# A change to a kernel

A Trainium2 kernel in Tile for eight cores. Each change is traced through the code before it is run; then its result is given, and at the end why.

## The inputs

From the reference program:

~~~python
kernel_name = 'mk_prb_d1_jaxref_r8_6be1d0'
_drawn_inputs = setup_float32
def setup_float32(seed: int=0):
    np.random.seed(seed)
    _w = jnp.asarray
    def _L0_attn_setup():
        import jax, jax.numpy as jnp
        import numpy as np
        import math
        HIDDEN = 128
        HEADS = 16
        HEAD_DIM = HIDDEN // HEADS
        B, S = (2, 256)
        def _xavier(key, shape):
            fan_in, fan_out = (shape[1], shape[0])
            limit = math.sqrt(6.0 / (fan_in + fan_out))
            return jax.random.uniform(key, shape, jnp.float32, -limit, limit)
        key = jax.random.key(0)
        ks = jax.random.split(key, 5)
        x = jax.random.normal(ks[0], (B, S, HIDDEN), jnp.float32)
        Wq = _xavier(ks[1], (HIDDEN, HIDDEN))
        Wk = _xavier(ks[2], (HIDDEN, HIDDEN))
        Wv = _xavier(ks[3], (HIDDEN, HIDDEN))
        Wo = _xavier(ks[4], (HIDDEN, HIDDEN))
        bq = jnp.zeros((HIDDEN,), jnp.float32)
        bk = jnp.zeros((HIDDEN,), jnp.float32)
        bv = jnp.zeros((HIDDEN,), jnp.float32)
        bo = jnp.zeros((HIDDEN,), jnp.float32)
        return {'x': x, 'Wq': Wq, 'bq': bq, 'Wk': Wk, 'bk': bk, 'Wv': Wv, 'bv': bv, 'Wo': Wo, 'bo': bo}
    _L0_attn_in = _L0_attn_setup()
    def _L0_ffn_setup():
        import jax, jax.numpy as jnp
        import numpy as np
        key = jax.random.key(0)
        k1, k2, k3 = jax.random.split(key, 3)
        B, T, D, E = (4, 256, 128, 8)
        x = jax.random.normal(k1, (B, T, D), dtype=jnp.float32)
        gate_w = jax.random.normal(k2, (E, D), dtype=jnp.float32) * (1.0 / np.sqrt(D))
        bound = float(np.sqrt(6.0 / (D + D)))
        We = jax.random.uniform(k3, (E, D, D), dtype=jnp.float32, minval=-bound, maxval=bound)
        return {'x': x, 'gate_w': gate_w, 'We': We}
    _L0_ffn_in = _L0_ffn_setup()
    _d = {'L0_attn_x': _L0_attn_in['x'], 'L0_attn_Wq': _L0_attn_in['Wq'], 'L0_attn_bq': _L0_attn_in['bq'], 'L0_attn_Wk': _L0_attn_in['Wk'], 'L0_attn_bk': _L0_attn_in['bk'], 'L0_attn_Wv': _L0_attn_in['Wv'], 'L0_attn_bv': _L0_attn_in['bv'], 'L0_attn_Wo': _L0_attn_in['Wo'], 'L0_attn_bo': _L0_attn_in['bo'], 'L0_ffn_gate_w': _L0_ffn_in['gate_w'], 'L0_ffn_We': _L0_ffn_in['We']}
    _x0 = _d['L0_attn_x']
    _d['L0_attn_x'] = jax.random.normal(jax.random.fold_in(jax.random.key(0), 1), (32, 256, 128), dtype=_x0.dtype)
    del _x0
    return _d
def setup_float32(seed=0):
    import zlib
    import numpy as np
    out = dict(_drawn_inputs(seed))
    spreads = {'L0_attn_bq': (0.0, 0.582),
     'L0_attn_bk': (0.0, 0.8),
     'L0_attn_bv': (0.0, 0.1),
     'L0_attn_bo': (0.0, 0.1)}
    factors = {}
    for name, (base, spread) in spreads.items():
        noise = np.random.default_rng([zlib.crc32(name.encode()), seed]).standard_normal(out[name].shape)
        drawn = base * np.exp(spread * noise) if base else spread * noise
        out[name] = jnp.asarray(drawn.astype(out[name].dtype))
    for name, factor in factors.items():
        out[name] = (out[name] * factor).astype(out[name].dtype)
    return out
def setup_inputs():
    return {k: jnp.asarray(v).astype(jnp.bfloat16) for k, v in setup_float32(0).items()}
~~~

## The kernel

This version passes the check below.

~~~python
import numpy as np
import ml_dtypes
from concourse import mybir
import concourse.bass as bass
from concourse.libnrt import (
    PhysicalAddress,
    get_dma_mask_from_physical,
    logical_to_physical_core_id,
)
BF = mybir.dt.bfloat16
F32 = mybir.dt.float32
AF = mybir.ActivationFunctionType
OP = mybir.AluOpType
AX = mybir.AxisListType
NEG = -1e30
def input_shard_spec():
    return {"L0_attn_x": (("core_a", "core_b", "hbm"), None, None)}
def bc(ap, axis, n):
    ap = ap.unsqueeze(axis)
    shape = list(ap.shape)
    shape[axis] = n
    return ap.to_broadcast(shape)
def constants():
    p = np.arange(128)
    ident = np.eye(128)
    r = p % 32
    col = np.arange(128)
    maskl = (r[:, None] == (col % 32)[None, :]).astype(np.float64)
    nat = 2 * (r % 16) + r // 16
    maskr = np.where(nat[:, None] > nat[None, 0:32], NEG, 0.0)
    kmask = ((p[:, None] % 32) // 8 == np.arange(128)[None, :] // 32).astype(np.float64)
    vmask = (p[:, None] // 32 == np.arange(4)[None, :]).astype(np.float64)
    selbo = np.zeros((128, 128))
    selbo[8, :] = 1.0
    ones = np.ones((128, 128))
    parts = dict(ident=ident, maskl=maskl, maskr=maskr, kmask=kmask,
                 vmask=vmask, selbo=selbo, ones=ones)
    off, o = {}, 0
    for k, v in parts.items():
        off[k] = (o, o + v.shape[1])
        o += v.shape[1]
    blob = np.concatenate(list(parts.values()), axis=1).astype(ml_dtypes.bfloat16)
    return blob, off
CHUNKS = [[0, 4], [1, 3], [2, 5, 6, 7]]
PIECES = {0: [(0, 128)], 1: [(32, 32), (64, 64)], 2: [(64, 64)], 3: [(96, 32)]}
def kernel(tc, ins, outs):
    nc = tc.nc
    x = ins["L0_attn_x"]
    out = outs[0]
    blob, off = constants()
    blob_d = nc.inline_tensor(blob.view(np.uint8), name="cblob").bitcast(BF)
    NB = blob.shape[1]
    scale = float(1.0 / np.sqrt(8.0))
    nc.scalar.preload_act_table_set("natural_log_exp_and_others")
    wscr = nc.dram_tensor("wscr", [64, 128], BF)
    with tc.sbuf_pool(name="sb", bufs=1) as sb, tc.sbuf_pool(name="eb", bufs=6) as eb, \
            tc.psum_pool(name="ps", bufs=1) as ps:
        def T(shape, dt, name):
            return sb.tile(shape, dt, name=name)
        xt = T([128, 4, 2, 128], BF, "xt")
        cb = T([128, NB], BF, "cb")
        rows = T([9, 128], BF, "rows")
        w4 = T([128, 4, 128], BF, "w4")
        we = T([128, 8, 128], BF, "we")
        C = {k: cb[:, a:b] for k, (a, b) in off.items()}
        bcol = T([128, 4], BF, "bcol")
        def xload(b0, b1):
            nc.sync.dma_start(out=xt[:, b0:b1].rearrange("p b t d -> p b (t d)"),
                              in_=x[b0:b1].rearrange("b (p t) d -> p b (t d)", t=2))
        def wload(i, n):
            nc.sync.dma_start(out=w4[:, i], in_=ins["L0_attn_" + n][:, :])
        def loads():
            for i, n in enumerate(["bq", "bk"]):
                nc.gpsimd.dma_start(out=bcol[:, i:i + 1], in_=ins["L0_attn_" + n][:].unsqueeze(1))
            xload(0, 1)
            nc.sync.dma_start(out=cb[:], in_=blob_d[:, :])
            wload(1, "Wk")
            wload(0, "Wq")
            xload(1, 4)
            wload(2, "Wv")
            nc.sync.dma_start(out=rows[0:8, :], in_=ins["L0_ffn_gate_w"][:, :])
            wload(3, "Wo")
            nc.sync.dma_start(out=we[:], in_=ins["L0_ffn_We"][:, :, :].rearrange("e d m -> d e m"))
            nc.gpsimd.dma_start(out=bcol[:, 2:3], in_=ins["L0_attn_bv"][:].unsqueeze(1))
            nc.gpsimd.dma_start(out=rows[8:9, :], in_=ins["L0_attn_bo"][:].unsqueeze(0))
        SA = ps.tile([128, 3, 512], F32, name="SA")
        SB = ps.tile([128, 2, 512], F32, name="SB")
        AVt = ps.tile([128, 512], F32, name="AV")
        AV = AVt[:, 0:288].rearrange("p (t s j e) -> p t s j e", t=2, s=4, j=4)
        MI = ps.tile([128, 512], F32, name="MI")
        FV = ps.tile([128, 512], F32, name="FV")
        MIb = MI[:].bitcast(BF).rearrange("p (a b) -> p a b", b=128)
        FVb = FV[:].bitcast(BF).rearrange("p (a b) -> p a b", b=128)
        SBb = SB[:].rearrange("p a b -> p (a b)").bitcast(BF).rearrange("p (a b) -> p a b", b=128)
        stats = T([128, 8, 6], F32, "stats")
        mv = T([128, 8, 2], F32, "mv")
        lnv = T([128, 8], F32, "lnv")
        rstd = T([128, 8], F32, "rstd")
        nm = T([128, 8], F32, "nm")
        epsc = T([128, 1], F32, "epsc")
        xn = T([128, 8, 128], BF, "xn")
        xT = T([128, 8, 128], BF, "xT")
        xnT = T([128, 4, 8, 2, 16], BF, "xnT")
        wT = T([128, 4, 128], BF, "wT")
        gT = T([128, 8], BF, "gT")
        gc = T([128, 8], F32, "gc")
        ghl = T([128, 16], BF, "ghl")
        bT = T([128, 4], F32, "bT")
        bqs = T([128, 1], F32, "bqs")
        bvb = T([128, 128], BF, "bvb")
        QT = T([128, 4, 256], BF, "QT")
        KT = T([128, 4, 8, 32], BF, "KT")
        Kz = T([128, 4, 8, 128], BF, "Kz")
        Vc = T([128, 4, 32, 9], BF, "Vc")
        Vx = T([128, 4, 32, 4, 9], BF, "Vx")
        vm = T([128, 4], F32, "vm")
        at = T([128, 4, 2, 128], BF, "at")
        attnT = T([128, 4, 256], BF, "attnT")
        rec = T([128, 4, 2, 16], F32, "rec")
        xc = T([128, 4, 256], F32, "xc")
        cbc = T([128, 128], F32, "cbc")
        wbt = T([128, 8, 8, 128], BF, "wbt")
        xs = T([128, 8, 8, 128], BF, "xs")
        yo = T([128, 4, 256], BF, "yo")
        recv = T([128, 8, 4, 256], BF, "recv")
        mm = nc.tensor.matmul
        def ln_bn(*bs):
            for b in bs:
                for t in range(2):
                    nc.vector.bn_stats(stats[:, 2 * b + t], xt[:, b, t])
        def ln_aggr(*bs):
            for b in bs:
                for t in range(2):
                    nc.vector.bn_aggr(mv[:, 2 * b + t], stats[:, 2 * b + t])
        def ln_rstd(b0, b1):
            s = slice(2 * b0, 2 * b1)
            nc.scalar.activation(lnv[:, s], mv[:, s, 1], AF.Ln, bias=epsc[:], scale=1.0)
            nc.scalar.activation(rstd[:, s], lnv[:, s], AF.Exp, scale=-0.5)
        def ln_xn(b):
            for i in (2 * b, 2 * b + 1):
                nc.vector.tensor_scalar(xn[:, i], xt[:, b, i % 2], mv[:, i, 0:1], rstd[:, i:i + 1],
                                        OP.subtract, OP.mult)
        def ln_xn_pool(b0, b1):
            sl = slice(2 * b0, 2 * b1)
            nc.gpsimd.tensor_scalar(nm[:, sl], mv[:, sl, 0], -1.0, 0.0, OP.mult, OP.add)
            for i in range(2 * b0, 2 * b1):
                nc.gpsimd.tensor_scalar(xn[:, i], xt[:, i // 2, i % 2], nm[:, i:i + 1], rstd[:, i:i + 1],
                                        OP.add, OP.mult)
        def x_t(b0, b1):
            for i in range(2 * (b1 - b0)):
                nc.tensor.transpose(FVb[:, i], xt[:, b0 + i // 2, i % 2], C["ident"])
        def x_ev(b0, b1):
            nc.scalar.activation(xT[:, 2 * b0:2 * b1], FVb[:, 0:2 * (b1 - b0)], AF.Copy)
        def xn_t(b):
            for t in range(2):
                nc.tensor.transpose(MIb[:, t], xn[:, 2 * b + t], C["ident"])
        def xn_ev(b):
            nc.vector.tensor_copy(xnT[:, b].rearrange("d k t p -> d t k p"),
                                  MIb[:, 0:2].rearrange("d t (k p) -> d t k p", p=16))
        def wtr(i, j):
            for k in range(i, j):
                nc.tensor.transpose(SBb[:, k], w4[:, k], C["ident"])
        def wev(i, j, eng=None):
            if eng is None:
                nc.scalar.activation(wT[:, i:j], SBb[:, i:j], AF.Copy)
            else:
                eng.tensor_copy(wT[:, i:j], SBb[:, i:j])
        def wo_t():
            nc.tensor.transpose(FVb[:, 0], w4[:, 3], C["ident"])
        def wo_ev():
            nc.vector.tensor_copy(wT[:, 3], FVb[:, 0])
        def bias():
            nc.vector.tensor_copy(bT[:, 0:2], bcol[:, 0:2])
            nc.vector.tensor_scalar(bqs[:], bT[:, 0:1], scale, None, OP.mult)
        def wgate_t():
            nc.tensor.transpose(FVb[:, 7, 0:8], rows[0:8, :], C["ident"][0:8, 0:8])
        def wgate_c():
            nc.vector.tensor_copy(gT[:], FVb[:, 7, 0:8])
        def wgate_m():
            mm(FV[:, 472:480], lhsT=C["ones"], rhs=gT[:], start=True, stop=True, skip_group_check=True)
        GD = [
            lambda: nc.vector.scalar_tensor_tensor(gc[:], FV[:, 472:480], -1.0 / 128.0, gT[:], OP.mult, OP.add),
            lambda: nc.vector.tensor_copy(ghl[:, 0:8], gc[:]),
            lambda: nc.vector.tensor_tensor(ghl[:, 8:16], gc[:], ghl[:, 0:8], OP.subtract),
        ]
        def qk_mm(b):
            r = xnT[:, b].rearrange("d k t p -> d (k t p)")
            mm(MI[:, 256:512], lhsT=wT[:, 1], rhs=r, start=True, stop=True)
            mm(MI[:, 0:256], lhsT=wT[:, 0], rhs=r, start=True, stop=True)
        def k_ev(b):
            nc.vector.tensor_scalar(KT[:, b].rearrange("d k p -> d (k p)"), MI[:, 256:512],
                                    bT[:, 1:2], None, OP.add)
        def q_ev(b):
            nc.scalar.activation(QT[:, b], MI[:, 0:256], AF.Identity, bias=bqs[:], scale=scale)
        def kz(b, ks, eng=None):
            o = Kz[:, b].rearrange("p k (j c) -> p k j c", j=4)
            km = C["kmask"].rearrange("p (j c) -> p j c", j=4)
            n = len(range(8)[ks])
            (eng or nc.vector).tensor_tensor(o[:, ks], bc(KT[:, b, ks], 2, 4), bc(km, 1, n), OP.mult)
        def v_ps(b):
            return AVt if b == 0 else MI
        def v_mm(b):
            P = v_ps(b)
            wv = wT[:, 2].rearrange("d (s j e) -> d j s e", s=4, j=4)
            for kb in range(8):
                l = xnT[:, b, kb].rearrange("d t p -> d (t p)")
                for j in range(4):
                    mm(P[32 * j:32 * j + 32, 32 * kb:32 * kb + 32], lhsT=l, rhs=wv[:, j],
                       start=(kb == 0), stop=(kb == 7), skip_group_check=True)
        def v_ev(b):
            nc.vector.tensor_copy(Vc[:, b, :, 0:8], v_ps(b)[:, 0:256].rearrange("p (a e) -> p a e", e=8))
        def v_x(b, nd):
            for j in range(4):
                eng = nc.vector if j < nd else nc.gpsimd
                eng.tensor_scalar(Vx[:, b, :, j], Vc[:, b], vm[:, j:j + 1], 1.0, OP.mult, OP.mult)
        def gates_mm():
            for i in range(8):
                for h in range(2):
                    mm(FV[:, 384 + 8 * i:392 + 8 * i], lhsT=xT[:, i], rhs=ghl[:, 8 * h:8 * h + 8],
                       start=(i == 0 and h == 0), stop=(h == 1), skip_group_check=True)
        z = FV[:, 384:448].rearrange("p (a e) -> p a e", e=8)
        top = T([128, 8, 8], F32, "top")
        dz = T([128, 8, 8], F32, "dz")
        sel = T([128, 8, 8], F32, "sel")
        ez = T([128, 8, 8], F32, "ez")
        sm = T([128, 8], F32, "sm")
        rs = T([128, 8], F32, "rs")
        wb = T([128, 8, 8], BF, "wb")
        wts = T([64, 128], BF, "wts")
        V = nc.vector
        def g_max():
            for i in range(8):
                V.max(top[:, i], z[:, i])
        G1 = [
            lambda: V.tensor_tensor(dz[:], z, bc(top[:, :, 0], 2, 8), OP.subtract),
            lambda: V.tensor_tensor(sel[:], z, bc(top[:, :, 1], 2, 8), OP.is_ge),
            lambda: V.tensor_tensor(dz[:], dz[:], bc(rstd[:], 2, 8), OP.mult),
        ]
        def g_exp():
            nc.scalar.activation(ez[:], dz[:], AF.Exp)
        G2 = [
            lambda: V.tensor_tensor(ez[:], ez[:], sel[:], OP.mult),
            lambda: V.tensor_reduce(sm[:], ez[:], AX.X, OP.add),
            lambda: V.reciprocal(rs[:], sm[:]),
            lambda: V.tensor_tensor(wb[:], ez[:], bc(rs[:], 2, 8), OP.mult),
        ]
        def wtrans():
            nc.tensor.transpose(FVb[0:64, 6], wb[:].rearrange("p a e -> p (a e)"), C["ident"])
        def wtrans_ev():
            V.tensor_copy(wts[:], FVb[0:64, 6])
            nc.sync.dma_start(out=wscr[:, :], in_=wts[:])
            for h in range(4):
                nc.sync.dma_start(
                    out=wbt[:, 2 * h:2 * h + 2].rearrange("p a e q -> p (a e q)"),
                    in_=wscr[16 * h:16 * h + 16, :].rearrange("a q -> (a q)").partition_broadcast(128))
        def xscale(i, eng=None):
            (eng or nc.vector).tensor_tensor(xs[:, i].rearrange("d e (k p) -> d e k p", p=16),
                                             bc(xnT[:, i // 2, :, i % 2], 1, 8),
                                             wbt[:, i].rearrange("d e (k p) -> d e k p", p=16), OP.mult)
        def resid():
            mm(FV[:, 256:384], lhsT=bvb[:], rhs=wT[:, 3], start=True, stop=False)
            mm(FV[:, 256:384], lhsT=C["selbo"][0:9, :], rhs=rows[:], start=False, stop=True)
        def bvb_():
            nc.vector.tensor_copy(bvb[:], bcol[:, 2:3].to_broadcast([128, 128]))
        def cbc_ev():
            nc.vector.tensor_copy(cbc[:], FV[:, 256:384])
        def resid_x(b):
            nc.gpsimd.tensor_tensor(xc[:, b].rearrange("p (t d) -> p t d", t=2), xt[:, b],
                                    bc(cbc[:], 1, 2), OP.add)
        def fill_mm(g, chunks):
            st = (SA, SB)[g % 2]
            m = len(chunks)
            os_ = [0] * m
            depth = max(len(CHUNKS[c]) for (_, c, _) in chunks)
            for n in range(depth):
                for i, (b, c, s) in enumerate(chunks):
                    if n >= len(CHUNKS[c]):
                        continue
                    kb = CHUNKS[c][n]
                    W = 256 - 32 * kb
                    R = slice(32 * s, 32 * s + 32)
                    mm(st[:, i, os_[i]:os_[i] + W], lhsT=Kz[R, b, kb], rhs=QT[R, b, 32 * kb:256],
                       start=(n == 0), stop=False, skip_group_check=True)
                for i, (b, c, s) in enumerate(chunks):
                    if n >= len(CHUNKS[c]):
                        continue
                    R = slice(32 * s, 32 * s + 32)
                    mm(st[:, i, os_[i]:os_[i] + 32], lhsT=C["maskl"][R, :], rhs=C["maskr"][R, :],
                       start=False, stop=True, skip_group_check=True)
                    os_[i] += 256 - 32 * CHUNKS[c][n]
            return None
        def fill_exp(g, chunks, es):
            st = (SA, SB)[g % 2]
            m = len(chunks)
            es[g] = eb.tile([128, 3, 384], BF, name="e")
            nc.scalar.activation(es[g][:, 0:m], st[:, 0:m, 0:384], AF.Exp)
        def av(chunk, ei):
            b, c, s = chunk
            o = 0
            for kb in CHUNKS[c]:
                for qb in range(kb, 8):
                    p0 = 32 * (qb % 4)
                    q = o + 32 * (qb - kb)
                    mm(AV[p0:p0 + 32, qb // 4, s], lhsT=ei[:, q:q + 32], rhs=Vx[:, b, 4 * kb + s],
                       start=(s == 0 and kb == 0 and qb < 4), stop=False, skip_group_check=True)
                o += 256 - 32 * kb
        def norm(b):
            a = AVt[:, 0:288].rearrange("p (t h e) -> p t h e", t=2, e=9)
            nc.vector.reciprocal(rec[:, b], a[:, :, :, 8])
            for t in range(2):
                nc.vector.tensor_tensor(at[:, b, t].rearrange("p (h e) -> p h e", e=8), a[:, t, :, 0:8],
                                        bc(rec[:, b, t], 2, 8), OP.mult)
        def attnt(b):
            for t in range(2):
                nc.tensor.transpose(MIb[:, t], at[:, b, t], C["ident"])
        def attn_ev(b):
            nc.vector.tensor_copy(attnT[:, b].rearrange("d (t k p) -> d k t p", t=2, p=16),
                                  MIb[:, 0:2].rearrange("d a (k t p) -> d (a k) t p", t=2, p=16))
        def ffn(b, ts=(0, 1)):
            for t in ts:
                i = 2 * b + t
                o = FV[:, 256 + 128 * t:384 + 128 * t]
                for e in range(8):
                    mm(o, lhsT=xs[:, i, e], rhs=we[:, e], start=(t == 0 and e == 0), stop=False,
                       skip_group_check=True)
        def wo(b):
            for t in range(2):
                o = FV[:, 256 + 128 * t:384 + 128 * t]
                mm(o, lhsT=attnT[:, b, 128 * t:128 * t + 128], rhs=wT[:, 3],
                   start=False, stop=True, skip_group_check=True)
        def yo_ev(b):
            nc.vector.tensor_tensor(yo[:, b], FV[:, 256:512], xc[:, b], OP.add)
        stream = [(b, c, s) for b in range(4) for c in range(3) for s in range(4)]
        fills, i = [], 0
        while i < 48:
            m = 3 if len(fills) % 2 == 0 else 2
            fills.append(stream[i:i + m])
            i += m
        es = {}
        hold = []
        left = [12] * 4
        def both(*fns):
            return list(fns)
        L = lambda f, *a: (lambda: f(*a))
        A8 = slice(0, 8)
        WARM = 6
        BG = {
            0: [L(v_mm, 0), L(xn_t, 1), L(wgate_m), L(ln_bn, 3), L(ln_aggr, 2, 3), L(v_ev, 0), GD[0], L(xn_ev, 1), GD[1],
                L(v_x, 0, 2), GD[2]],
            1: [L(ln_rstd, 2, 4), L(qk_mm, 1), L(gates_mm), L(k_ev, 1), L(g_max), L(kz, 1, A8)] + G1,
            2: [L(q_ev, 1), L(ln_xn_pool, 2, 4)],
            3: [L(g_exp), L(v_mm, 1), L(wo_t), G2[0], L(v_ev, 1), G2[1], L(wo_ev), G2[2], L(bvb_), G2[3], L(v_x, 1, 0)],
            4: [L(xn_t, 2), L(xn_ev, 2)],
            5: [L(wtrans), L(qk_mm, 2), L(wtrans_ev), L(k_ev, 2), L(kz, 2, A8), L(resid), L(cbc_ev), L(resid_x, 0)],
            6: [L(q_ev, 2), L(norm, 0)],
            7: [L(v_mm, 2), L(v_ev, 2), L(v_x, 2, 0), L(resid_x, 1)],
            8: [L(attnt, 0), L(attn_ev, 0)],
            9: [L(xn_t, 3), L(xn_ev, 3)],
            10: [L(qk_mm, 3), L(k_ev, 3), L(kz, 3, A8), L(xscale, 0), L(resid_x, 2)],
            11: [L(q_ev, 3), L(norm, 1), L(xscale, 1), L(xscale, 3, nc.gpsimd)],
            12: [L(v_mm, 3), L(ffn, 0, (0,)), L(v_ev, 3), L(v_x, 3, 2), L(xscale, 2)],
            13: [L(ffn, 0, (1,)), L(wo, 0), L(yo_ev, 0), L(attnt, 1), L(attn_ev, 1), L(xscale, 4)],
            14: [L(ffn, 1, (0,)), L(xscale, 5), L(resid_x, 3), L(xscale, 7, nc.gpsimd)],
            15: [L(ffn, 1, (1,)), L(wo, 1), L(yo_ev, 1), L(xscale, 6)],
            16: [L(norm, 2), L(ffn, 2, (0,))],
            17: [L(attnt, 2), L(attn_ev, 2), L(ffn, 2, (1,)), L(wo, 2), L(yo_ev, 2)],
            18: [L(ffn, 3, (0,)), L(ffn, 3, (1,))],
        }
        norm_at = {6: 0, 11: 1, 16: 2}
        def flush(normed):
            while hold:
                ch, ei = hold[0]
                if ch[0] > 0 and left[ch[0] - 1] == 0 and (ch[0] - 1) not in normed:
                    return
                hold.pop(0)
                av(ch, ei)
                left[ch[0]] -= 1
        with tc.manual_schedule():
            loads()
            nc.gpsimd.memset(epsc[:], 1e-5)
            nc.gpsimd.memset(Vc[:, :, :, 8:9], 1.0)
            nc.gpsimd.tensor_copy(vm[:], C["vmask"])
            outer = tc.collective(replica_groups=[list(range(8))], shared_outs=[recv[:]], sems=4)
            cc = outer.__enter__()
            dm = T([128, 512], BF, "dm")
            nc.vector.memset(dm[:], 0.5)
            for i in range(WARM):
                mm(AVt[:], lhsT=dm[:, 0:128], rhs=dm[:], start=True, stop=True)
            def warm(n):
                for _ in range(n):
                    mm(AVt[:, 288:512], lhsT=dm[:, 0:128], rhs=dm[:, 0:224], start=False, stop=True,
                       skip_group_check=True)
            ln_bn(0)
            ln_aggr(0)
            ln_rstd(0, 1)
            bias()
            x_t(0, 1)
            x_ev(0, 1)
            wtr(0, 2)
            wev(0, 2)
            ln_xn(0)
            xn_t(0)
            xn_ev(0)
            x_t(1, 4)
            x_ev(1, 4)
            qk_mm(0)
            warm(6)
            wgate_t()
            ln_bn(1)
            k_ev(0)
            q_ev(0)
            ln_aggr(1)
            kz(0, slice(0, 8, 4))
            ln_rstd(1, 2)
            wtr(2, 3)
            warm(3)
            fill_mm(0, fills[0])
            kz(0, slice(1, 4))
            wgate_c()
            kz(0, slice(5, 8), nc.gpsimd)
            ln_xn_pool(1, 2)
            wev(2, 3, nc.vector)
            ln_bn(2)
            for g, ch in enumerate(fills):
                fill_exp(g, ch, es)
                if g + 1 < len(fills):
                    fill_mm(g + 1, fills[g + 1])
                if g > 0:
                    hold.extend((c, es[g - 1][:, i]) for i, c in enumerate(fills[g - 1]))
                if g >= 2:
                    flush([b for gg, b in norm_at.items() if gg < g])
                for fn in BG.get(g, []):
                    fn()
                if g not in norm_at:
                    warm(4 if g < 2 else 2)
            hold.extend((c, es[len(fills) - 1][:, i]) for i, c in enumerate(fills[-1]))
            flush([0, 1, 2])
            norm(3)
            attnt(3)
            attn_ev(3)
            wo(3)
            yo_ev(3)
        if True:
            ov = out[:, :, :].rearrange("(r b) (p t) d -> p r b (t d)", b=4, t=2)
            for arm in tc.SwitchCoreId([mybir.EngineType.Pool, mybir.EngineType.SP], n=256):
                rank = arm.logical % 8
                me = logical_to_physical_core_id(arm.logical, arm.node_id_4)
                base = arm.logical - rank
                root = logical_to_physical_core_id(base, arm.node_id_4)
                pa = PhysicalAddress.from_phys(root, node_id=arm.node_id_4)
                if rank == 0:
                    masks = [get_dma_mask_from_physical(
                        logical_to_physical_core_id(base + r, arm.node_id_4), root) for r in range(1, 8)]
                    total = sum(bin(m).count("1") for m in masks)
                    cc.wait_entry_barrier(synchronizes=[recv[:]])
                    for b in range(4):
                        nc.sync.dma_start(out=ov[:, 0, b], in_=yo[:, b])
                        cc.wait_inc(cc.sems[b], total, acquire=[recv[:, 1:8, b]])
                        nc.sync.dma_start(out=ov[:, 1:8, b], in_=recv[:, 1:8, b])
                else:
                    mask = get_dma_mask_from_physical(me, root)
                    for b in range(4):
                        cc.remote_dma(recv[:, rank, b], yo[:, b], remote_sem=cc.sems[b], pid=pa.pnc,
                                      routing_id=pa.rid, dma_engine_mask=mask)
        outer.__exit__(None, None, None)
~~~

## The check

Each version is built for the chip and then run in the instruction-level simulator with its race detector on. The run must end, and the outputs must be finite and agree with the reference within bounds. A version can fail by a data race, a semaphore race, a deadlock, NaN or inf, wrong values, a read of memory that it has not written, or a refusal by the build. The simulator fills memory that was never written with NaN and refuses most reads of bytes that still belong to an earlier tile. Tile gives a tile its slot at its first write; tiles of one tag take their slots in the order in which the code first writes them, while other ready work may be reordered; a deadlock over slots is found when the kernel is built.

## Change 1, to the kernel above

~~~diff
--- before.py
+++ after.py
@@ -28,12 +28,15 @@
     maskl = (r[:, None] == (col % 32)[None, :]).astype(np.float64)
     nat = 2 * (r % 16) + r // 16
     maskr = np.where(nat[:, None] > nat[None, 0:32], NEG, 0.0)
+    maskp = np.zeros((128, 384))
+    for c in (0, 96, 160, 192, 288, 352):
+        maskp[:, c:c + 32] = maskr
     kmask = ((p[:, None] % 32) // 8 == np.arange(128)[None, :] // 32).astype(np.float64)
     vmask = (p[:, None] // 32 == np.arange(4)[None, :]).astype(np.float64)
     selbo = np.zeros((128, 128))
     selbo[8, :] = 1.0
     ones = np.ones((128, 128))
-    parts = dict(ident=ident, maskl=maskl, maskr=maskr, kmask=kmask,
+    parts = dict(ident=ident, maskl=maskl, maskr=maskr, maskp=maskp, kmask=kmask,
                  vmask=vmask, selbo=selbo, ones=ones)
     off, o = {}, 0
     for k, v in parts.items():
@@ -41,8 +44,12 @@
         o += v.shape[1]
     blob = np.concatenate(list(parts.values()), axis=1).astype(ml_dtypes.bfloat16)
     return blob, off
-CHUNKS = [[0, 4], [1, 3], [2, 5, 6, 7]]
-PIECES = {0: [(0, 128)], 1: [(32, 32), (64, 64)], 2: [(64, 64)], 3: [(96, 32)]}
+PARTS = [
+    [(0, 0, 0, 256), (256, 1, 128, 128)],
+    [(0, 2, 128, 128), (128, 3, 128, 128), (256, 4, 128, 128)],
+    [(0, 1, 32, 96), (96, 2, 64, 64), (160, 3, 96, 32), (192, 5, 160, 96), (288, 6, 192, 64), (352, 7, 224, 32)],
+]
+USES = [[(0, 0), (0, 1), (1, 1)], [(2, 1), (3, 1), (4, 1)], [(1, 0), (2, 0), (3, 0), (5, 1), (6, 1), (7, 1)]]
 def kernel(tc, ins, outs):
     nc = tc.nc
     x = ins["L0_attn_x"]
@@ -267,43 +274,59 @@
         def resid_x(b):
             nc.gpsimd.tensor_tensor(xc[:, b].rearrange("p (t d) -> p t d", t=2), xt[:, b],
                                     bc(cbc[:], 1, 2), OP.add)
+        ep = [sb.tile([128, 3, 2, 3, 128], BF, name=f"ep{i}") for i in range(3)]
         def fill_mm(g, chunks):
             st = (SA, SB)[g % 2]
-            m = len(chunks)
-            os_ = [0] * m
-            depth = max(len(CHUNKS[c]) for (_, c, _) in chunks)
+            depth = max(len(PARTS[c]) for (_, c, _) in chunks)
             for n in range(depth):
                 for i, (b, c, s) in enumerate(chunks):
-                    if n >= len(CHUNKS[c]):
+                    if n >= len(PARTS[c]):
                         continue
-                    kb = CHUNKS[c][n]
-                    W = 256 - 32 * kb
+                    o, kb, q, W = PARTS[c][n]
                     R = slice(32 * s, 32 * s + 32)
-                    mm(st[:, i, os_[i]:os_[i] + W], lhsT=Kz[R, b, kb], rhs=QT[R, b, 32 * kb:256],
+                    mm(st[:, i, o:o + W], lhsT=Kz[R, b, kb], rhs=QT[R, b, q:q + W],
                        start=(n == 0), stop=False, skip_group_check=True)
-                for i, (b, c, s) in enumerate(chunks):
-                    if n >= len(CHUNKS[c]):
-                        continue
-                    R = slice(32 * s, 32 * s + 32)
-                    mm(st[:, i, os_[i]:os_[i] + 32], lhsT=C["maskl"][R, :], rhs=C["maskr"][R, :],
-                       start=False, stop=True, skip_group_check=True)
-                    os_[i] += 256 - 32 * CHUNKS[c][n]
-            return None
+            for i, (b, c, s) in enumerate(chunks):
+                R = slice(32 * s, 32 * s + 32)
+                o, src = ((0, "maskr"), (256, "maskr"), (0, "maskp"))[c]
+                w = C[src].shape[1]
+                mm(st[:, i, o:o + w], lhsT=C["maskl"][R, :], rhs=C[src][R, :],
+                   start=False, stop=True, skip_group_check=True)
+        pcount = [0]
         def fill_exp(g, chunks, es):
             st = (SA, SB)[g % 2]
-            m = len(chunks)
-            es[g] = eb.tile([128, 3, 384], BF, name="e")
-            nc.scalar.activation(es[g][:, 0:m], st[:, 0:m, 0:384], AF.Exp)
-        def av(chunk, ei):
+            es[g] = []
+            nf = sum(1 for ch in chunks if ch[1] < 2)
+            i0 = 0
+            runs = []
+            for i, ch in enumerate(chunks):
+                kind = ch[1] == 2
+                if runs and runs[-1][0] == kind:
+                    runs[-1][2] = i + 1
+                else:
+                    runs.append([kind, i, i + 1])
+            for kind, a, z in runs:
+                if not kind:
+                    e = eb.tile([128, 3, 384], BF, name="e")
+                    nc.scalar.activation(e[:, 0:z - a], st[:, a:z, 0:384], AF.Exp)
+                    for i in range(a, z):
+                        es[g].append((chunks[i], [e[:, i - a, 128 * k:128 * k + 128] for k in range(3)]))
+                else:
+                    e = ep[pcount[0] % 3]
+                    pcount[0] += 1
+                    v = st[:, a:z, 0:384].rearrange("p c (t w) -> p c t w", t=2)
+                    o = 0
+                    for k in range(3):
+                        W = 96 - 32 * k
+                        nc.scalar.activation(e[:, 0:z - a, :, k, 128 - W:128], v[:, :, :, o:o + W], AF.Exp)
+                        o += W
+                    for i in range(a, z):
+                        es[g].append((chunks[i], [e[:, i - a, k // 3, k % 3] for k in range(6)]))
+        def av(chunk, ls):
             b, c, s = chunk
-            o = 0
-            for kb in CHUNKS[c]:
-                for qb in range(kb, 8):
-                    p0 = 32 * (qb % 4)
-                    q = o + 32 * (qb - kb)
-                    mm(AV[p0:p0 + 32, qb // 4, s], lhsT=ei[:, q:q + 32], rhs=Vx[:, b, 4 * kb + s],
-                       start=(s == 0 and kb == 0 and qb < 4), stop=False, skip_group_check=True)
-                o += 256 - 32 * kb
+            for (kb, t), l in zip(USES[c], ls):
+                mm(AV[:, t, s], lhsT=l, rhs=Vx[:, b, 4 * kb + s].rearrange("p j e -> p (j e)"),
+                   start=(s == 0 and kb == 0 and t == 0), stop=False, skip_group_check=True)
         def norm(b):
             a = AVt[:, 0:288].rearrange("p (t h e) -> p t h e", t=2, e=9)
             nc.vector.reciprocal(rec[:, b], a[:, :, :, 8])
@@ -348,23 +371,23 @@
             0: [L(v_mm, 0), L(xn_t, 1), L(wgate_m), L(ln_bn, 3), L(ln_aggr, 2, 3), L(v_ev, 0), GD[0], L(xn_ev, 1), GD[1],
                 L(v_x, 0, 2), GD[2]],
             1: [L(ln_rstd, 2, 4), L(qk_mm, 1), L(gates_mm), L(k_ev, 1), L(g_max), L(kz, 1, A8)] + G1,
-            2: [L(q_ev, 1), L(ln_xn_pool, 2, 4)],
-            3: [L(g_exp), L(v_mm, 1), L(wo_t), G2[0], L(v_ev, 1), G2[1], L(wo_ev), G2[2], L(bvb_), G2[3], L(v_x, 1, 0)],
+            2: [L(q_ev, 1), L(ln_xn_pool, 2, 4), L(wo_t)],
+            3: [L(g_exp), L(v_mm, 1), G2[0], L(v_ev, 1), G2[1], L(wo_ev), G2[2], L(bvb_), G2[3], L(v_x, 1, 0)],
             4: [L(xn_t, 2), L(xn_ev, 2)],
             5: [L(wtrans), L(qk_mm, 2), L(wtrans_ev), L(k_ev, 2), L(kz, 2, A8), L(resid), L(cbc_ev), L(resid_x, 0)],
             6: [L(q_ev, 2), L(norm, 0)],
             7: [L(v_mm, 2), L(v_ev, 2), L(v_x, 2, 0), L(resid_x, 1)],
             8: [L(attnt, 0), L(attn_ev, 0)],
-            9: [L(xn_t, 3), L(xn_ev, 3)],
-            10: [L(qk_mm, 3), L(k_ev, 3), L(kz, 3, A8), L(xscale, 0), L(resid_x, 2)],
-            11: [L(q_ev, 3), L(norm, 1), L(xscale, 1), L(xscale, 3, nc.gpsimd)],
-            12: [L(v_mm, 3), L(ffn, 0, (0,)), L(v_ev, 3), L(v_x, 3, 2), L(xscale, 2)],
-            13: [L(ffn, 0, (1,)), L(wo, 0), L(yo_ev, 0), L(attnt, 1), L(attn_ev, 1), L(xscale, 4)],
-            14: [L(ffn, 1, (0,)), L(xscale, 5), L(resid_x, 3), L(xscale, 7, nc.gpsimd)],
-            15: [L(ffn, 1, (1,)), L(wo, 1), L(yo_ev, 1), L(xscale, 6)],
-            16: [L(norm, 2), L(ffn, 2, (0,))],
-            17: [L(attnt, 2), L(attn_ev, 2), L(ffn, 2, (1,)), L(wo, 2), L(yo_ev, 2)],
-            18: [L(ffn, 3, (0,)), L(ffn, 3, (1,))],
+            9: [L(xn_t, 3), L(xn_ev, 3), L(xscale, 0)],
+            10: [L(qk_mm, 3), L(k_ev, 3), L(kz, 3, A8), L(xscale, 1), L(resid_x, 2)],
+            11: [L(q_ev, 3), L(norm, 1), L(ffn, 0, (0,)), L(xscale, 3, nc.gpsimd)],
+            12: [L(v_mm, 3), L(ffn, 0, (1,)), L(v_ev, 3), L(v_x, 3, 2), L(xscale, 2)],
+            13: [L(wo, 0), L(yo_ev, 0), L(attnt, 1), L(attn_ev, 1), L(xscale, 4)],
+            14: [L(ffn, 1, (0, 1)), L(xscale, 5), L(resid_x, 3), L(xscale, 7, nc.gpsimd)],
+            15: [L(wo, 1), L(yo_ev, 1), L(xscale, 6)],
+            16: [L(norm, 2), L(ffn, 2, (0, 1))],
+            17: [L(attnt, 2), L(attn_ev, 2)],
+            18: [L(wo, 2), L(yo_ev, 2), L(ffn, 3, (0, 1))],
         }
         norm_at = {6: 0, 11: 1, 16: 2}
         def flush(normed):
@@ -380,6 +403,8 @@
             nc.gpsimd.memset(epsc[:], 1e-5)
             nc.gpsimd.memset(Vc[:, :, :, 8:9], 1.0)
             nc.gpsimd.tensor_copy(vm[:], C["vmask"])
+            for t_ in ep:
+                nc.gpsimd.memset(t_[:], 0.0)
             outer = tc.collective(replica_groups=[list(range(8))], shared_outs=[recv[:]], sems=4)
             cc = outer.__enter__()
             dm = T([128, 512], BF, "dm")
@@ -426,14 +451,14 @@
                 if g + 1 < len(fills):
                     fill_mm(g + 1, fills[g + 1])
                 if g > 0:
-                    hold.extend((c, es[g - 1][:, i]) for i, c in enumerate(fills[g - 1]))
-                if g >= 2:
+                    hold.extend(es[g - 1])
+                if g >= 3:
                     flush([b for gg, b in norm_at.items() if gg < g])
                 for fn in BG.get(g, []):
                     fn()
                 if g not in norm_at:
-                    warm(4 if g < 2 else 2)
-            hold.extend((c, es[len(fills) - 1][:, i]) for i, c in enumerate(fills[-1]))
+                    warm(2 if g < 2 else 0)
+            hold.extend(es[len(fills) - 1])
             flush([0, 1, 2])
             norm(3)
             attnt(3)
~~~

### Trace

1. Hunks in order.
 - `constants`: adds `maskp` [128,384], so the blob grows by 384 columns. `CHUNKS`/`PIECES` are replaced by `PARTS` and `USES`.
 - `fill_mm`/`fill_exp`/`av`: new score pieces in SA and SB, one mask matmul per chunk, three fixed tiles `ep0..2`, and `es[g]` as a list. `av` now writes 128 query rows of bank AV.
 - `BG`: moves `wo_t`, `xscale`, `ffn`, `wo` and `yo_ev`.
 - Prologue: three Pool memsets of `ep`.
 - Loop: `hold` takes lists, flush starts at g >= 3, and there are fewer `warm` calls.

2. Do the pieces cover the causal triangle?
 - Chunk 0 holds kb0 for queries 0..255 and kb1 for 128..255.
 - Chunk 1 holds kb2, kb3 and kb4 for 128..255.
 - Chunk 2 holds kb1 (96 wide), kb2 (64), kb3 (32), then kb5, kb6, kb7 with the same widths.
 - The offsets 0, 96, 160, 192, 288, 352 match `maskp`, and every chunk totals 384. Diagonals outside chunk 2 are kb0 at column 0 and kb4 at column 256, matching `((0, "maskr"), (256, "maskr"), ...)`. The mapping is right.

3. PSUM bits in SA/SB. `start=(n == 0)` runs first in bank i with M=128, so all four quadrants of that bank are cleared. Later pieces land on clear bits and overwrite; the mask lands on set bits and adds. This is the `has_written` behaviour the Trainium skill gives in "PSUM — Partial Sum Buffer". One bank receives a single s per fill, so row tiles are not mixed within it.

4. The exp placement. `v` splits 384 into t=2 by 192. For k=0,1,2, W=96,64,32 at o=0,96,160, written to `128 - W:128`. Columns below 128-W stay at the memset zero and no exp ever writes them. `USES[2]` order (1,0),(2,0),(3,0),(5,1),(6,1),(7,1) agrees with `e[:, i - a, k // 3, k % 3]`. Both operands are [128, n, 2, W], n at most 3.

5. Are `ep` tiles overwritten before their `av`?
 - Fills take 3,2,3,2,... chunks, 19 fills. Chunk indices with c==2 are 8..11, 20..23, 32..35, 44..47, so `ep` is used at g = 3,4,8,9,12,13,14,17,18 with slots 0,1,2,0,1,2,0,1,2.
 - Reads: g3 at trip 4, g4 at 5, g8 at 9, g9 at 10, g12 at 13, g13 at 14, g14 at 15, g17 at 18, and g18 after the loop.
 - Slot 0 is rewritten at g9 and g14, slot 1 at g12 and g17, slot 2 at g13 and g18. Each rewrite follows the read in program order.

6. Pool "eb", 6 buffers. Tiles appear at g0,1,2,4,5,6,7,9,10,11,12,14,15,16,17. The seventh (g7) reuses g0's slot, read at trip 3. The tenth (g11) reuses g4's, whose chunk 12 is blocked until trip 7, still earlier than g11. The fourteenth (g16) reuses g9's, read at trip 12. No slot cycle arises.

7. Norm order. Chunk 11 is consumed at trip 5 and norm(0) is in BG[6]; chunk 23 at trip 10, norm(1) at 11; chunk 35 at trip 15, norm(2) at 16. AV for the next b resumes at trips 7, 12 and 17 by `(ch[0] - 1) not in normed`. The start matmul (s=0, kb=0, t=0) comes first for each b and has M=128, clearing all quadrants; later columns overwrite. Output [128,4,9] against a flat 36-column rhs has equal counts; `v_mm` already pairs a flat output with a three-dimensional rhs.

8. BG moves.
 - `wo_t` in BG[2] writes FV words 0..63, and `wo_ev` in BG[3] reads them; gates use words 384..447, whose data a transpose of other words leaves in place.
 - ffn(0) at 11 and 12 follows xscale 0 at 9 and 1 at 10. ffn(1) at 14 follows 3 at 11 and 2 at 12. ffn(2) at 16 follows 4 and 5. ffn(3) at 18 follows 6, 7 and `yo_ev(2)`.
 - No other FV matmul falls inside an open ffn/wo group.

9. Who writes the `Kz` bytes that the first fill reads? `fills[0]` is chunks (0,0,0),(0,0,1),(0,0,2), all c=0. `PARTS[0]` is `[(0, 0, 0, 256), (256, 1, 128, 128)]`, so at n=1 the matmul is `lhsT=Kz[R, b, kb]` with b=0, kb=1 for R = 0:32, 32:64, 64:96.
 - The prologue before it issues `kz(0, slice(0, 8, 4))`, which writes ks 0 and 4 only. That suited the old chunk `[0, 4]`.
 - Next come `ln_rstd(1, 2)`, `wtr(2, 3)`, `warm(3)` and `fill_mm(0, fills[0])`; only afterwards `kz(0, slice(1, 4))` writes ks 1..3.
 - No hunk touches these lines: the prologue hunk ends around `dm = T(...)`, and the next begins inside the fill loop.

10. Could something else order or supply those bytes? `Kz` is written only by `kz`, and for b=0 the earlier call covers no part of block 1. A dependency is traced from program order, so the later write becomes a write-after-read behind the matmul, not a producer. The block-1 columns (256 B per partition) therefore hold never-written memory when TensorE loads them. `fill_mm(1)` is issued after all three `kz(0, ...)` calls, so only the first fill is hit.

11. Consequence. Unwritten SBUF is NaN in the simulator. Columns 256..383 of SA banks 0..2 would become NaN, pass through exp and reach AV at t=1 for heads of s=0..2. The unwritten read comes before any NaN product.

12. Space: `ep` adds 3 x 4608 B and cb 768 B, while the largest tiles (`wbt`, `xs`, `recv`) are 16 KiB each; the whole stays far below the limit.

13. Weighing: the mask, placement, rotation and BG moves all close. One fault stands and is certain on every schedule, since program order itself puts the write of `Kz[:, 0, 1]` behind its read in `fill_mm(0, ...)`. The forecast is a failure by reading memory that was never written, with NaN as its downstream symptom.

Verdict before the run: it reads memory that it has not written, or goes out of bounds (chance of passing: 3 in 100).

### Result

The version read memory that it had not written, or went out of bounds.

~~~text
concourse.bass_interp.WorkerFailure: Worker process crashed during simulation: 1 (exit code 1), 2 (exit code 1), 3 (exit code 1), 4 (exit code 1), 5 (exit code 1), 6 (exit code 1), 7 (exit code 1), 8 (exit code 1)
Worker 1 raised RuntimeError: Attempt to read data for sbuf tensor Kz_133 (id: 30) accessed memory that's uninitialized
(The other workers' errors are in this exception's `raised`, and on stderr.)
~~~

## Trying a fix

Steps 9 and 10 found it: the message's `Kz_133` is the tile `Kz`, and the unwritten bytes are block 1 of batch 0, read by `fill_mm(0, fills[0])`. The first `kz` call must supply blocks 0 and 1; the second takes 2 to 4, so each block is still written once.

~~~diff
--- before.py
+++ after.py
@@ -436,10 +436,10 @@
             q_ev(0)
             ln_aggr(1)
-            kz(0, slice(0, 8, 4))
+            kz(0, slice(0, 2))
             ln_rstd(1, 2)
             wtr(2, 3)
             warm(3)
             fill_mm(0, fills[0])
-            kz(0, slice(1, 4))
+            kz(0, slice(2, 5))
             wgate_c()
             kz(0, slice(5, 8), nc.gpsimd)
~~~

`fills[0]` holds only chunks of kind 0, whose pieces use blocks 0 and 1, both now written first. `fills[1]` also needs 2, 3 and 4, written before its fill; blocks 5 to 7 keep their Pool call. The patch adds no bytes and no instruction. The remaining risk is a fault hidden behind the first read, most likely in the untried exp placement or the 36-column `av` product; recounting both shows none. Chance of passing: 89 in 100.

The patched version passed the check.

The pass confirms that the first fill now finds both of its `Kz` blocks written, and that the mask, the `ep` tiles and the `BG` moves hold together in the simulator; the patched version was not run on a chip. The patch cures the fault and gives up no part of the change: block 4 merely moves behind the first fill, which does not read it.

## Why change 1 failed

The deciding rule is that in straight code a matmul's read of a tile that only this core's own instructions write needs a write of those bytes earlier in program order; a write placed later is held behind the read and cannot feed it. It comes from the code and the run. Before the change, `CHUNKS[0]` was `[0, 4]`, exactly the blocks of the strided slice. A chip would be harmed too (not run): TensorE would multiply leftover bytes into batch 0 scores.

The trace in hindsight. The forecast was right. Steps 9 and 10 decided it, and both hold. Recounted: three chunks in `fills[0]`, 256 B per partition for one block, nine `ep` uses, fifteen "eb" tiles, 4608 B per `ep` tile; all agree. The NaN path in step 11 was not run, since the read itself stopped the simulation. The patched version leaves the mask, the `ep` rotation and the `BG` moves unchanged, so its pass bears out steps 2 to 8 as far as the check reaches. Step 9 took the prologue lines between the hunks as unchanged from the printed kernel, and the patch, which applied to them, confirms this.

To carry over. When a change regroups which key blocks a matmul chunk consumes, list the blocks that the first fill reads and check them against the partial producer calls issued before it, especially strided slices that were cut to the old grouping.
